# A change to a kernel

A Trainium2 kernel in Tile for eight cores. Each change is traced through the code before it is run; then its result is given, and at the end why.

## The inputs

From the reference program:

~~~python
kernel_name = 'mk_adj_resnorm_d2_adj_64_15752b'
def setup_float32(seed: int = 0):
    np.random.seed(seed)
    _w = jnp.asarray
    def _rec_inputs():
        import jax
        import jax.numpy as jnp
        _gk = jax.random.key(0)
        x = -0.0005207 + 1.001 * jax.random.normal(jax.random.fold_in(_gk, 1), (16, 1024, 64), jnp.float32)
        _w = (1.0 + jnp.arange(1024, dtype=jnp.float32)) ** -0.5
        _w = _w / _w.mean()
        _pij = jnp.clip(0.015625 * _w[:, None] * _w[None, :], 0.0, 1.0)
        _a = jax.random.uniform(jax.random.fold_in(_gk, 2), (1024, 1024)) < _pij
        _a = jnp.logical_or(_a, jnp.swapaxes(_a, -1, -2))
        _a = jnp.logical_or(_a, jnp.eye(1024, dtype=bool))
        _af = _a.astype(jnp.float32)
        _af = _af * jax.random.uniform(jax.random.fold_in(_gk, 3), (1024, 1024), jnp.float32, 0.05, 1)
        adj = _af
        return x, adj
    x, adj = _rec_inputs()
    def _L0_gnn_setup():
        import jax, jax.numpy as jnp
        import numpy as np
        B, N, C_IN, C_OUT = (16, 2048, 64, 64)
        key = jax.random.key(0)
        ks = jax.random.split(key, 7)
        scale = 1.0 / np.sqrt(C_IN)
        return {'x': jax.random.normal(ks[0], (B, N, C_IN), dtype=jnp.float32), 'adj': jax.random.uniform(ks[1], (N, N), dtype=jnp.float32), 'Wq': jax.random.normal(ks[2], (C_OUT, C_IN), dtype=jnp.float32) * scale, 'bq': jax.random.normal(ks[3], (C_OUT,), dtype=jnp.float32) * scale, 'Wk': jax.random.normal(ks[4], (C_OUT, C_IN), dtype=jnp.float32) * scale, 'bk': jax.random.normal(ks[5], (C_OUT,), dtype=jnp.float32) * scale, 'Wv': jax.random.normal(ks[6], (C_OUT, C_IN), dtype=jnp.float32) * scale}
    _L0_gnn_all = _L0_gnn_setup()
    _L0_gnn_in = {k: v for k, v in _L0_gnn_all.items() if k in ('Wq', 'bq', 'Wk', 'bk', 'Wv', )}
    del _L0_gnn_all
    def _L1_gnn_setup():
        import jax, jax.numpy as jnp
        import numpy as np
        B, N, IN_SIZE, K, OUT = (32, 2048, 64, 2, 64)
        NUM_MATRICES = 2 * K + 1
        key = jax.random.key(0)
        k1, k2, k3, k4 = jax.random.split(key, 4)
        inputs_and_state = jax.random.normal(k1, (B, N, IN_SIZE), dtype=jnp.float32)
        support0 = jax.random.uniform(k2, (N, N), dtype=jnp.float32) / N
        support1 = jax.random.uniform(k3, (N, N), dtype=jnp.float32) / N
        fan_in, fan_out = (IN_SIZE * NUM_MATRICES, OUT)
        std = 1.414 * np.sqrt(2.0 / (fan_in + fan_out))
        weight = jax.random.normal(k4, (fan_in, fan_out), dtype=jnp.float32) * std
        bias = jnp.zeros((OUT,), dtype=jnp.float32)
        return {'inputs_and_state': inputs_and_state, 'support0': support0, 'support1': support1, 'weight': weight, 'bias': bias}
    _L1_gnn_all = _L1_gnn_setup()
    _L1_gnn_in = {k: v for k, v in _L1_gnn_all.items() if k in ('weight', 'bias', )}
    del _L1_gnn_all
    return {
        "x": x,
        "adj": adj,
        "L0_gnn_Wq": _L0_gnn_in["Wq"],
        "L0_gnn_bq": _L0_gnn_in["bq"],
        "L0_gnn_Wk": _L0_gnn_in["Wk"],
        "L0_gnn_bk": _L0_gnn_in["bk"],
        "L0_gnn_Wv": _L0_gnn_in["Wv"],
        "L1_gnn_weight": _L1_gnn_in["weight"],
        "L1_gnn_bias": _L1_gnn_in["bias"],
    }
def setup_inputs():
    return {k: jnp.asarray(v).astype(jnp.bfloat16) for k, v in setup_float32(0).items()}
~~~

## The kernel

This version passes the check below.

~~~python
from concourse import mybir
import concourse.bass as bass
from concourse.masks import make_identity
F32 = mybir.dt.float32
BF = mybir.dt.bfloat16
ACT = mybir.ActivationFunctionType
ALU = mybir.AluOpType
AX = mybir.AxisListType
def input_shard_spec():
    return {"x": (("core_a", "core_b", "hbm"), None, None)}
def kernel(tc, ins, outs):
    nc = tc.nc
    E = mybir.EngineType
    with (
        tc.tile_pool(name="const", bufs=1) as cp,
        tc.tile_pool(name="data", bufs=1) as dp,
        tc.tile_pool(name="small", bufs=2) as sp,
        tc.tile_pool(name="psM", bufs=1, space=bass.MemoryType.PSUM) as psM,
    ):
        adjT = [dp.tile([128, 8, 4, 128], BF, name=f"adjT{half}") for half in range(2)]
        every = [dp.tile([128, 8, 512], BF, name=f"every{b}") for b in range(2)]
        with (
            tc.collective(replica_groups=[list(range(8))], shared_outs=[adjT[0][:], adjT[1][:], every[0][:], every[1][:]], sems=4) as cc,
            tc.manual_schedule(engines={E.PE, E.DVE, E.Activation, E.Pool}),
        ):
            body(tc, ins, outs, cc, cp, dp, sp, psM, adjT, every)
def body(tc, ins, outs, cc, cp, dp, sp, psM, adjT, every):
    nc = tc.nc
    x, adj = ins["x"], ins["adj"]
    wq, wk, bk, wv = (ins["L0_gnn_" + k] for k in ("Wq", "Wk", "bk", "Wv"))
    w1, b1 = ins["L1_gnn_weight"], ins["L1_gnn_bias"]
    out = outs[0]
    ident = cp.tile([128, 128], BF, name="ident")
    make_identity(nc, ident[:])
    x_sb = dp.tile([128, 2, 8, 64], BF, name="x_sb")
    wqk = cp.tile([64, 3, 64], BF, name="wqk")
    bk_sb = cp.tile([64, 1], BF, name="bk_sb")
    w1_sb = cp.tile([128, 5, 64], BF, name="w1_sb")
    bias_bc = cp.tile([128, 64], BF, name="bias_bc")
    adj_sb = dp.tile([128, 1024], BF, name="adj_sb")
    xv = x.rearrange("b (p t) c -> p b t c", t=8)
    nc.sync.dma_start(out=x_sb[:, 0], in_=xv[:, 0])
    nc.scalar.dma_start(out=wqk[:, 0, :], in_=wq[:, :])
    nc.scalar.dma_start(out=wqk[:, 1, :], in_=wk[:, :])
    nc.scalar.dma_start(out=bk_sb[:, 0:1], in_=bk[:].rearrange("(p f) -> p f", f=1))
    pid = nc.sync.partition_id()
    nc.sync.dma_start(out=adj_sb[:], in_=adj.rearrange("(p t) m -> p t m", t=8)[:, bass.ds(pid, 1), :].rearrange("p t m -> p (t m)"))
    nc.sync.dma_start(out=x_sb[:, 1], in_=xv[:, 1])
    nc.sync.dma_start(out=wqk[:, 2, :], in_=wv[:, :])
    nc.scalar.preload_act_table_set("natural_log_exp_and_others")
    w1v = w1.rearrange("(k c) o -> c k o", c=64)
    nc.gpsimd.dma_start(out=w1_sb[0:64], in_=w1v)
    nc.gpsimd.dma_start(out=w1_sb[64:128], in_=w1v)
    nc.gpsimd.dma_start(out=bias_bc[:], in_=b1[:].rearrange("(f c) -> f c", f=1).broadcast_to([128, 64]))
    cen = cp.tile([128, 128], BF, name="cen")
    nc.vector.memset(cen[:], 0.0)
    nc.vector.memset(cen[0:64, 0:64], -1.0 / 64)
    nc.vector.memset(cen[64:128, 64:128], -1.0 / 64)
    ones2 = cp.tile([128, 128], BF, name="ones2")
    nc.vector.memset(ones2[:], 0.0)
    nc.vector.memset(ones2[0:64, 0:64], 1.0 / 64)
    nc.vector.memset(ones2[64:128, 64:128], 1.0 / 64)
    onesblk = cp.tile([128, 2], BF, name="onesblk")
    nc.vector.memset(onesblk[:], 0.0)
    nc.vector.memset(onesblk[0:64, 0:1], 1.0 / 64)
    nc.vector.memset(onesblk[64:128, 1:2], 1.0 / 64)
    eps = cp.tile([128, 1], F32, name="eps")
    nc.vector.memset(eps[:], 1e-5)
    wvblk = cp.tile([128, 128], BF, name="wvblk")
    nc.vector.memset(wvblk[:], 0.0)
    w3blk = cp.tile([128, 3, 128], BF, name="w3blk")
    nc.vector.memset(w3blk[:], 0.0)
    nc.vector.tensor_add(cen[:], cen[:], ident[:])
    at = cp.tile([128, 128], BF, name="at")
    dvec = cp.tile([128, 1], F32, name="dvec")
    xt = [dp.tile([128, 512], BF, name=f"xt{b}") for b in range(2)]
    gt = [dp.tile([128, 1024], BF, name=f"gt{b}") for b in range(2)]
    v_sb = dp.tile([128, 8, 2, 64], BF, name="v_sb")
    negm = cp.tile([128, 16], F32, name="negm")
    ssum = cp.tile([128, 16], F32, name="ssum")
    rsum = cp.tile([128, 16], F32, name="rsum")
    Ex = dp.tile([128, 16, 1024], BF, name="Ex")
    us = dp.tile([128, 16, 64], BF, name="us")
    u_sb = dp.tile([128, 2, 8, 64], F32, name="u_sb")
    slot = dp.tile([128, 2, 512], BF, name="slot")
    P = {}
    def bank(tag, dtype=F32, shape=(128, 512)):
        return psM.tile(list(shape), dtype, name=tag)
    def transpose_x(b, pst):
        P["xt"] = pst
        for i in range(4):
            nc.tensor.transpose(pst[:, i, :], x_sb[:, b, 2 * i : 2 * i + 2, :].rearrange("p h c -> p (h c)"), ident[:])
    def xt_out(b):
        nc.vector.tensor_copy(xt[b][:], P["xt"][:].rearrange("a t p -> a (t p)"))
    def g_mm(b, h, psg):
        P["g", h] = psg
        nc.tensor.matmul(psg[:], lhsT=at[64 * h : 64 * h + 64, :], rhs=xt[b][64 * h : 64 * h + 64, :], start=True, stop=True)
    def g_out_act(b, h, lo, hi):
        nc.scalar.activation(gt[b][:, 512 * h + lo : 512 * h + hi], P["g", h][:, lo:hi], ACT.Identity, bias=dvec[:, 0:1])
    def g_out_dve(b, h, lo, hi):
        nc.vector.tensor_scalar(gt[b][:, 512 * h + lo : 512 * h + hi], P["g", h][:, lo:hi], dvec[:, 0:1], None, op0=ALU.add)
    def v_mm(b, tag):
        psv = P["v"] = bank(tag)
        for i in range(4):
            nc.tensor.matmul(psv[:, 128 * i : 128 * i + 128], lhsT=xt[b][:, 128 * i : 128 * i + 128], rhs=wvblk[:], start=True, stop=True, skip_group_check=True)
    def v_out(b):
        nc.scalar.copy(v_sb[:, :, b], P["v"][:].rearrange("p (t c) -> p t c", c=64))
    S = {}
    def s_mm(k):
        b, t = divmod(k, 8)
        S[k] = ps = psS.tile([128, 1024], F32, name="S")
        col = 512 * (t % 2) + 128 * (t // 2)
        for h in range(2):
            hs = slice(64 * h, 64 * h + 64)
            nc.tensor.matmul(ps[:, 512 * h : 512 * h + 512], lhsT=gt[b][hs, col : col + 128], rhs=xt[b][hs, :], start=True, stop=True)
    def s_max(k):
        nc.vector.tensor_reduce(negm[:, k : k + 1], S[k][:], axis=AX.X, op=ALU.max, negate=True)
    def s_exp(k):
        nc.scalar.activation(Ex[:, k, :], S[k][:], ACT.Exp, bias=negm[:, k : k + 1], accum_out=ssum[:, k : k + 1])
    with tc.tile_pool(name="ps0", bufs=1, space=bass.MemoryType.PSUM) as ps0:
        t0 = [ps0.tile([128, 4, 128], BF, name="b0"), *(ps0.tile([128, 512], F32, name=f"b{k}") for k in range(1, 6))]
        transpose_x(0, t0[0])
        xt_out(0)
        psw = t0[1]
        for h in range(2):
            hs = slice(64 * h, 64 * h + 64)
            nc.tensor.matmul(psw[hs, 0:128], lhsT=wqk[:, 1], rhs=wqk[:, 0].unsqueeze(1).broadcast_to([64, 2, 64]), start=True, stop=True, skip_group_check=True)
        nc.vector.tensor_copy(at[:], psw[:, 0:128])
        g_mm(0, 0, t0[4])
        g_mm(0, 1, t0[5])
        for h in range(2):
            hs = slice(64 * h, 64 * h + 64)
            nc.tensor.matmul(psw[hs, 192:193], lhsT=wqk[:, 0], rhs=bk_sb[:], start=True, stop=True, skip_group_check=True)
        nc.vector.tensor_copy(dvec[:], psw[:, 192:193])
        g_out_dve(0, 0, 0, 256)
        g_out_act(0, 1, 0, 256)
        g_out_dve(0, 0, 256, 512)
        def adj_block(half):
            pt = bank(("mm", "acc")[half], BF, (128, 4, 128))
            for t in range(4):
                nc.tensor.transpose(pt[:, t, :], adj_sb[:, 4 * half + t :: 8], ident[:])
            nc.scalar.copy(slot[:, half], pt[:].rearrange("m t n -> m (t n)"))
            if half == 0:
                g_out_act(0, 1, 256, 512)
            inc = cc.remote_dma_broadcast_einops(adjT[half][:].rearrange("m r t n -> m r (t n)"), slot[:, half], remote_sem=cc.sems[half], repeat="R p f -> S p R f")
            cc.wait_inc(cc.sems[half], inc, acquire=[adjT[half][:]])
        adj_block(0)
        for h in range(2):
            hs = slice(64 * h, 64 * h + 64)
            nc.tensor.matmul(psw[hs, 128:192], lhsT=wqk[:, 2], rhs=cen[0:64, 0:64], start=True, stop=True, skip_group_check=True)
        for h in range(2):
            hs = slice(64 * h, 64 * h + 64)
            nc.scalar.copy(wvblk[hs, hs], psw[hs, 128:192])
    psS_cm = tc.tile_pool(name="psS", bufs=3, space=bass.MemoryType.PSUM, reuse_waits="tile")
    psS = psS_cm.__enter__()
    s_mm(0)
    s_max(0)
    adj_block(1)
    s_mm(1)
    s_exp(0)
    v_mm(0, "mm")
    v_out(0)
    s_mm(2)
    w3 = cp.tile([128, 3, 64], F32, name="w3")
    w24 = cp.tile([128, 64], F32, name="w24")
    nc.gpsimd.tensor_add(w24[:], w1_sb[:, 2], w1_sb[:, 4])
    nc.gpsimd.tensor_add(w3[:, 0], w24[:], w24[:])
    nc.gpsimd.tensor_add(w3[:, 1], w1_sb[:, 1], w1_sb[:, 3])
    nc.gpsimd.tensor_sub(w3[:, 2], w1_sb[:, 0], w24[:])
    for h in range(2):
        hs = slice(64 * h, 64 * h + 64)
        nc.gpsimd.tensor_add(w3[hs, 2], w3[hs, 2], ident[hs, hs])
    w3m = cp.tile([128, 4], F32, name="w3m")
    bias_c = cp.tile([128, 64], BF, name="bias_c")
    def w3_means():
        nc.vector.tensor_reduce(w3m[:, 0:3], w3[:], axis=AX.X, op=ALU.add)
        nc.vector.tensor_reduce(w3m[:, 3:4], bias_bc[:], axis=AX.X, op=ALU.add)
        nc.vector.tensor_scalar_mul(w3m[:], w3m[:], 1.0 / 64)
        for k in range(3):
            for h in range(2):
                hs = slice(64 * h, 64 * h + 64)
                nc.gpsimd.tensor_scalar(w3blk[hs, k, hs], w3[hs, k], w3m[hs, k : k + 1], None, op0=ALU.subtract)
        nc.gpsimd.tensor_scalar(bias_c[:], bias_bc[:], w3m[:, 3:4], None, op0=ALU.subtract)
    ob = [dp.tile([128, 8, 64], BF, name=f"o{b}") for b in range(2)]
    biasb = bias_c[:].unsqueeze(1).broadcast_to([128, 8, 64])
    def w3_mm(dst, lhs, k, start):
        for i in range(4):
            nc.tensor.matmul(dst[:, 128 * i : 128 * i + 128], lhsT=lhs[:, 128 * i : 128 * i + 128], rhs=w3blk[:, k], start=start and i == 0, stop=False, skip_group_check=True)
    def a_blk(tn, tm):
        return adjT[tm // 4][:, tn, tm % 4, :]
    def u_mm(b, half, tag, part=None):
        if half == 0 and part != 1:
            P["u", b] = bank(tag)
        for tn in range(8) if part is None else range(4 * part, 4 * part + 4):
            for tm in range(4 * half, 4 * half + 4):
                nc.tensor.matmul(P["u", b][:, 64 * tn : 64 * tn + 64], lhsT=a_blk(tn, tm), rhs=v_sb[:, tm, b], start=tn == 0 and tm == 0, stop=tm == 7, skip_group_check=True)
    def u_out(b):
        nc.scalar.copy(u_sb[:, b].rearrange("p t c -> p (t c)"), P["u", b][:])
    def recip(lo, hi):
        nc.vector.reciprocal(rsum[:, lo:hi], ssum[:, lo:hi])
    def us_pool(k):
        nc.gpsimd.tensor_scalar(us[:, k], u_sb[:, k // 8, k % 8], rsum[:, k : k + 1], None, op0=ALU.mult)
    def hop(dst, rhs, tms, tns, start):
        for k, tn in enumerate(tns):
            for tm in tms:
                nc.tensor.matmul(dst[:, 64 * k : 64 * k + 64], lhsT=a_blk(tn, tm), rhs=rhs[:, tm], start=start and k == 0 and tm == 0, stop=tm == 7, skip_group_check=True)
    def ln2(b, pv, lo, hi):
        n = hi - lo
        sq2 = sp.tile([128, n, 64], F32, name=f"sq2_{n}")
        ss = sp.tile([128, n], F32, name=f"ss_{n}")
        l2 = sp.tile([128, n], F32, name=f"l2_{n}")
        rs2 = sp.tile([128, n], F32, name=f"rs2_{n}")
        pv = pv.rearrange("p (t c) -> p t c", c=64)
        nc.scalar.activation(sq2[:], pv, ACT.Square)
        yield
        nc.vector.tensor_reduce(ss[:], sq2[:], axis=AX.X, op=ALU.add)
        nc.scalar.activation(l2[:], ss[:], ACT.Ln, bias=eps[:, 0:1], scale=1.0 / 64)
        nc.scalar.activation(rs2[:], l2[:], ACT.Exp, scale=-0.5)
        yield
        nc.vector.tensor_tensor(ob[b][:, lo:hi], pv, rs2[:].unsqueeze(2).broadcast_to([128, n, 64]), op=ALU.mult)
        send(b, lo, hi)
        yield
    ov = out.rearrange("(r b) (p t) c -> b p r (t c)", b=2, t=8)
    def send(b, lo, hi):
        if hi < 8:
            return
        inc = cc.remote_dma_broadcast_einops(every[b][:], ob[b][:].rearrange("p t c -> p (t c)"), remote_sem=cc.sems[2 + b], repeat="R p f -> S p R f")
        cc.wait_inc(cc.sems[2 + b], inc, acquire=[every[b][:]])
    sq0 = dp.tile([128, 512], BF, name="sq0")
    lv0 = dp.tile([128, 512], F32, name="lv0")
    rs0 = dp.tile([128, 512], F32, name="rs0")
    xn0 = dp.tile([128, 512], BF, name="xn0")
    z20 = dp.tile([128, 8, 64], BF, name="z20")
    a0 = dp.tile([128, 8, 64], BF, name="a0")
    z20f = z20[:].rearrange("p t c -> p (t c)")
    a0f = a0[:].rearrange("p t c -> p (t c)")
    def av0(lo, hi):
        if lo == 0:
            P["acc0"] = bank("mm")
            nc.tensor.matmul(P["acc0"][:], lhsT=cen[:], rhs=xt[0][:], start=True, stop=False, skip_group_check=True)
        for k in range(lo, hi):
            for h in range(2):
                nc.tensor.matmul(P["acc0"][64 * h : 64 * h + 64, :], lhsT=us[:, k], rhs=Ex[:, k, 512 * h : 512 * h + 512], start=False, stop=k == 7, skip_group_check=True)
    def var0_mm():
        P["var0"] = bank("acc")
        nc.tensor.matmul(P["var0"][:], lhsT=ones2[:], rhs=sq0[:], start=True, stop=True)
    def rstd0_act():
        nc.scalar.activation(lv0[:], P["var0"][:], ACT.Ln, bias=eps[:, 0:1])
        nc.scalar.activation(rs0[:], lv0[:], ACT.Exp, scale=-0.5)
    def z20_mm():
        P["z20"] = bank("mm")
        w3_mm(P["z20"], xn0, 0, True)
    def a0_mm(part):
        if part == 0:
            P["a0"] = bank("acc")
            w3_mm(P["a0"], xn0, 1, True)
        hop(P["a0"][:, 256 * part : 256 * part + 256], z20, range(8), range(4 * part, 4 * part + 4), False)
    def y0_mm(part, tns=None):
        if part == 0:
            P["y0"] = bank("mm")
            nc.tensor.matmul(P["y0"][:], lhsT=ident[:], rhs=biasb, start=True, stop=False, skip_group_check=True)
            w3_mm(P["y0"], xn0, 2, False)
        for tn in tns or range(4):
            tn += 4 * part
            hop(P["y0"][:, 64 * tn : 64 * tn + 64], a0, range(8), [tn], False)
    def nop():
        pass
    def us_pools(lo, hi):
        for k in range(lo, hi):
            us_pool(k)
    fill = [
        (lambda: transpose_x(1, bank("acc", BF, (128, 4, 128))), nop, lambda: xt_out(1)),
        (lambda: (g_mm(1, 0, bank("mm")), v_mm(1, "acc")), lambda: v_out(1), lambda: g_out_dve(1, 0, 0, 512)),
        (lambda: u_mm(0, 0, "mm", 0), nop, nop),
        (lambda: (g_mm(1, 1, bank("acc")), u_mm(0, 0, "mm", 1)), lambda: g_out_act(1, 1, 0, 512), w3_means),
        (lambda: u_mm(1, 0, "acc"), nop, lambda: recip(0, 4)),
        (lambda: u_mm(0, 1, "mm"), lambda: u_out(0), nop),
        (lambda: u_mm(1, 1, "acc", 0), nop, lambda: (recip(4, 6), us_pools(0, 6))),
        (lambda: u_mm(1, 1, "acc", 1), lambda: u_out(1), lambda: (recip(6, 8), us_pools(6, 8))),
        (lambda: av0(0, 5), nop, nop),
        (lambda: av0(5, 8), lambda: nc.scalar.activation(sq0[:], P["acc0"][:], ACT.Square), nop),
        (var0_mm, rstd0_act, nop),
        (nop, nop, lambda: (nc.vector.tensor_tensor(xn0[:], P["acc0"][:], rs0[:], op=ALU.mult), recip(8, 10), us_pools(8, 10))),
        (z20_mm, nop, lambda: (nc.vector.tensor_copy(z20f, P["z20"][:]), recip(10, 11), us_pools(10, 11))),
        (lambda: a0_mm(0), nop, lambda: (recip(11, 12), us_pools(11, 12))),
        (lambda: a0_mm(1), lambda: nc.scalar.copy(a0f, P["a0"][:]), lambda: (recip(12, 14), us_pools(12, 14))),
        (lambda: y0_mm(0), nop, nop),
    ]
    for k in range(16):
        pe, act, dve = fill[k]
        pe()
        if k + 3 < 16:
            s_mm(k + 3)
        if k + 1 < 16:
            s_max(k + 1)
        dve()
        if k + 1 < 16:
            s_exp(k + 1)
        act()
    psS_cm.__exit__(None, None, None)
    with tc.tile_pool(name="psT", bufs=1, space=bass.MemoryType.PSUM, reuse_waits="tile") as psT:
        T = [psT.tile([128, 512], F32, name=f"t{k}") for k in range(6)]
        acc1 = [T[2], T[3]]
        psv, pz2, pz1, pz0 = T[4], T[5], T[0], T[1]
        def av1(k):
            for q in range(2):
                for h in range(2):
                    nc.tensor.matmul(acc1[q][64 * h : 64 * h + 64, 0:256], lhsT=us[:, k], rhs=Ex[:, k, 512 * h + 256 * q : 512 * h + 256 * q + 256], start=False, stop=k == 15, skip_group_check=True)
        for q in range(2):
            nc.tensor.matmul(acc1[q][:, 0:256], lhsT=cen[:], rhs=xt[1][:, 256 * q : 256 * q + 256], start=True, stop=False, skip_group_check=True)
        for k in range(8, 14):
            av1(k)
        for k in (14, 15):
            recip(k, k + 1)
            nc.vector.tensor_scalar(us[:, k], u_sb[:, 1, k - 8], rsum[:, k : k + 1], None, op0=ALU.mult)
            av1(k)
        y0_mm(1, range(0, 2))
        yc = dp.tile([128, 2, 256], BF, name="yc")
        sq = dp.tile([128, 2, 256], BF, name="sq")
        for q in range(2):
            nc.vector.tensor_copy(yc[:, 1 - q], acc1[1 - q][:, 0:256])
            nc.scalar.activation(sq[:, q], acc1[q][:, 0:256], ACT.Square)
        for i in range(4):
            nc.tensor.matmul(psv[:, 2 * i : 2 * i + 2], lhsT=sq[:, i // 2, 128 * (i % 2) : 128 * (i % 2) + 128], rhs=onesblk[:], start=True, stop=True, skip_group_check=True)
        ycf = yc[:].rearrange("p q n -> p (q n)")
        for k, pz in enumerate((pz2, pz1, pz0)):
            w3_mm(pz, ycf, k, True)
        y0_mm(1, range(2, 4))
        lnv = dp.tile([128, 8], F32, name="lnv")
        rstd = dp.tile([128, 8], F32, name="rstd")
        nc.scalar.activation(lnv[:], psv[:, 0:8], ACT.Ln, bias=eps[:, 0:1])
        nc.scalar.activation(rstd[:], lnv[:], ACT.Exp, scale=-0.5)
        l0 = ln2(0, P["y0"][:], 0, 8)
        next(l0)
        z2 = dp.tile([128, 8, 64], BF, name="z2")
        z1 = dp.tile([128, 8, 64], F32, name="z1")
        z0 = dp.tile([128, 8, 64], BF, name="z0")
        def z_out(dst, src, lo, hi):
            nc.vector.tensor_tensor(dst[:, lo:hi], src[:].rearrange("p (t c) -> p t c", c=64)[:, lo:hi], rstd[:, lo:hi].unsqueeze(2).broadcast_to([128, hi - lo, 64]), op=ALU.mult)
        z_out(z2, pz2, 0, 4)
        z_out(z2, pz2, 4, 8)
        pa = [T[2], T[3]]
        lo4, hi4 = range(4), range(4, 8)
        hop(pa[0], z2, lo4, lo4, True)
        hop(pa[1], z2, lo4, hi4, True)
        z_out(z1, pz1, 0, 8)
        hop(pa[0], z2, hi4, lo4, False)
        next(l0)
        a1 = dp.tile([128, 8, 64], BF, name="a1")
        def a1_out(g):
            nc.vector.tensor_tensor(a1[:, 4 * g : 4 * g + 4], pa[g][:, 0:256].rearrange("p (t c) -> p t c", c=64), z1[:, 4 * g : 4 * g + 4], op=ALU.add)
        a1_out(0)
        hop(pa[1], z2, hi4, hi4, False)
        a1_out(1)
        z_out(z0, pz0, 0, 8)
        next(l0)
        py = [T[4], T[5]]
        for g in range(2):
            nc.tensor.matmul(py[g][:, 0:256], lhsT=ident[:], rhs=bias_c[:].unsqueeze(1).broadcast_to([128, 4, 64]), start=True, stop=False, skip_group_check=True)
            hop(py[g], a1, lo4, (lo4, hi4)[g], False)
        l1 = [ln2(1, py[g][:, 0:256], 4 * g, 4 * g + 4) for g in range(2)]
        for g in range(2):
            nc.tensor.matmul(py[g][:, 0:256], lhsT=ident[:], rhs=z0[:, 4 * g : 4 * g + 4], start=False, stop=False, skip_group_check=True)
            hop(py[g], a1, hi4, (lo4, hi4)[g], False)
            next(l1[g])
        for _ in range(2):
            for g in range(2):
                next(l1[g])
    for b in range(2):
        nc.sync.dma_start(out=ov[b][:, 0:4], in_=every[b][:, 0:4])
        (nc.gpsimd if b == 0 else nc.scalar).dma_start(out=ov[b][:, 4:8], in_=every[b][:, 4:8])
~~~

## The check

Each version is built for the chip and then run in the instruction-level simulator with its race detector on. The run must end, and the outputs must be finite and agree with the reference within bounds. A version can fail by a data race, a semaphore race, a deadlock, NaN or inf, wrong values, a read of memory that it has not written, or a refusal by the build. The simulator fills memory that was never written with NaN and refuses most reads of bytes that still belong to an earlier tile. Tile gives a tile its slot at its first write; tiles of one tag take their slots in the order in which the code first writes them, while other ready work may be reordered; a deadlock over slots is found when the kernel is built. The race detector takes semaphore waits and drains, with what follows from them, as order. Queue order serves between TensorE's matmuls and transposes, except in the row-tile case below; on another engine it does not order a compute instruction's write after an earlier compute instruction's read, whatever the distance. It also counts as data races, when nothing orders them, two engines on one PSUM bank and 32-partition quadrant, reads included; two matmuls from different row tiles of one tiling mode into one bank and quadrant; and two Pool instructions in which different Q7 cores both read or both write the same 16 partitions, the cores being counted from each operand's start partition. A wait on an engine's compute instruction covers its earlier compute instructions. Most reads of SBUF or PSUM bytes last written under another tensor's name are refused, padding included.

## Change 1, to the kernel above

~~~diff
--- before.py
+++ after.py
@@ -1,5 +1,6 @@
 from concourse import mybir
 import concourse.bass as bass
+from concourse.libnrt import CoreAddress, get_dma_mask_from_physical, logical_to_physical_core_id
 from concourse.masks import make_identity
 F32 = mybir.dt.float32
 BF = mybir.dt.bfloat16
@@ -18,9 +19,9 @@
         tc.tile_pool(name="psM", bufs=1, space=bass.MemoryType.PSUM) as psM,
     ):
         adjT = [dp.tile([128, 8, 4, 128], BF, name=f"adjT{half}") for half in range(2)]
-        every = [dp.tile([128, 8, 512], BF, name=f"every{b}") for b in range(2)]
+        every = [dp.tile([128, 7, n], BF, name=f"every{k}") for k, n in enumerate((512, 256, 256))]
         with (
-            tc.collective(replica_groups=[list(range(8))], shared_outs=[adjT[0][:], adjT[1][:], every[0][:], every[1][:]], sems=4) as cc,
+            tc.collective(replica_groups=[list(range(8))], shared_outs=[adjT[0][:], adjT[1][:], *(e[:] for e in every)], sems=5) as cc,
             tc.manual_schedule(engines={E.PE, E.DVE, E.Activation, E.Pool}),
         ):
             body(tc, ins, outs, cc, cp, dp, sp, psM, adjT, every)
@@ -222,10 +223,20 @@
         yield
     ov = out.rearrange("(r b) (p t) c -> b p r (t c)", b=2, t=8)
     def send(b, lo, hi):
-        if hi < 8:
-            return
-        inc = cc.remote_dma_broadcast_einops(every[b][:], ob[b][:].rearrange("p t c -> p (t c)"), remote_sem=cc.sems[2 + b], repeat="R p f -> S p R f")
-        cc.wait_inc(cc.sems[2 + b], inc, acquire=[every[b][:]])
+        land = every[0 if b == 0 else 1 + lo // 4]
+        sem = cc.sems[2 + (0 if b == 0 else 1 + lo // 4)]
+        for arm in tc.SwitchCoreId(engines=[mybir.EngineType.Pool], n=128):
+            base, rank = arm.logical - arm.logical % 8, arm.logical % 8
+            phys = [logical_to_physical_core_id(base + r) for r in range(8)]
+            masks = [get_dma_mask_from_physical(phys[r], phys[0]) for r in range(8)]
+            to = CoreAddress.from_physical(phys[0])
+            if rank:
+                cc.remote_dma(land[:, rank - 1], ob[b][:, lo:hi].rearrange("p t c -> p (t c)"), remote_sem=sem, pid=to.pnc, routing_id=to.rid, dma_engine_mask=masks[rank])
+            else:
+                cc.wait_inc(sem, sum(m.bit_count() for m in masks[1:]), acquire=[land[:]])
+        cols = slice(64 * lo, 64 * hi)
+        nc.sync.dma_start(out=ov[b][:, 0:1, cols], in_=ob[b][:, lo:hi].rearrange("p t c -> p (t c)").unsqueeze(1))
+        nc.sync.dma_start(out=ov[b][:, 1:8, cols], in_=land[:])
     sq0 = dp.tile([128, 512], BF, name="sq0")
     lv0 = dp.tile([128, 512], F32, name="lv0")
     rs0 = dp.tile([128, 512], F32, name="rs0")
@@ -284,7 +295,7 @@
         (z20_mm, nop, lambda: (nc.vector.tensor_copy(z20f, P["z20"][:]), recip(10, 11), us_pools(10, 11))),
         (lambda: a0_mm(0), nop, lambda: (recip(11, 12), us_pools(11, 12))),
         (lambda: a0_mm(1), lambda: nc.scalar.copy(a0f, P["a0"][:]), lambda: (recip(12, 14), us_pools(12, 14))),
-        (lambda: y0_mm(0), nop, nop),
+        (nop, nop, nop),
     ]
     for k in range(16):
         pe, act, dve = fill[k]
@@ -314,7 +325,7 @@
             recip(k, k + 1)
             nc.vector.tensor_scalar(us[:, k], u_sb[:, 1, k - 8], rsum[:, k : k + 1], None, op0=ALU.mult)
             av1(k)
-        y0_mm(1, range(0, 2))
+        y0_mm(0)
         yc = dp.tile([128, 2, 256], BF, name="yc")
         sq = dp.tile([128, 2, 256], BF, name="sq")
         for q in range(2):
@@ -325,7 +336,7 @@
         ycf = yc[:].rearrange("p q n -> p (q n)")
         for k, pz in enumerate((pz2, pz1, pz0)):
             w3_mm(pz, ycf, k, True)
-        y0_mm(1, range(2, 4))
+        y0_mm(1)
         lnv = dp.tile([128, 8], F32, name="lnv")
         rstd = dp.tile([128, 8], F32, name="rstd")
         nc.scalar.activation(lnv[:], psv[:, 0:8], ACT.Ln, bias=eps[:, 0:1])
@@ -366,6 +377,3 @@
         for _ in range(2):
             for g in range(2):
                 next(l1[g])
-    for b in range(2):
-        nc.sync.dma_start(out=ov[b][:, 0:4], in_=every[b][:, 0:4])
-        (nc.gpsimd if b == 0 else nc.scalar).dma_start(out=ov[b][:, 4:8], in_=every[b][:, 4:8])
~~~

### Trace

1. Hunks, in order.
- Import: three core-address helpers.
- `every`: two tiles `[128, 8, 512]` become three tiles `[128, 7, n]` with n = 512, 256, 256, so slots for seven ranks. The collective goes from `sems=4` to `sems=5`.
- `send`: the `hi < 8` return and the broadcast go. Pool arms per core appear, with `cc.remote_dma` on ranks 1 to 7 and `cc.wait_inc` on rank 0. Two SP DMAs to `ov` follow.
- `fill[15]`: `y0_mm(0)` is removed.
- Tail: `y0_mm(1, range(0, 2))` becomes `y0_mm(0)`, and `y0_mm(1, range(2, 4))` becomes `y0_mm(1)`.
- End: the four output DMAs from `every` are removed.

2. Space. The old landing tiles took 2 × 8 × 512 × 2 = 16384 bytes per partition. The new ones take 7 × (512 + 256 + 256) × 2 = 14336, so SBUF use shrinks.

3. Indices in `send`. `ln2(0, ..., 0, 8)` calls `send(0, 0, 8)`, giving `every[0]` and `cc.sems[2]`. `ln2(1, ..., 0, 4)` gives `every[1 + 0]` and `cc.sems[3]`. `ln2(1, ..., 4, 8)` gives `every[2]` and `cc.sems[4]`. The adjacency uses sems 0 and 1, so all five are distinct. Source widths are 8·64 = 512 and 4·64 = 256, which match `land[:, rank - 1]`. Shapes and semaphore numbers agree.

4. Are the moved `y0_mm` calls still complete? `y0_mm(0)` allocates `P["y0"] = bank("mm")`, runs the bias matmul with `start=True`, adds `w3_mm(..., 2, False)` and then hops for tn 0 to 3. `y0_mm(1)` has `tns=None`, so `range(4)` plus 4 gives tn 4 to 7. Before the change the coverage was 0 to 3, then 4 to 5, then 6 to 7. Nothing is missing, and `l0 = ln2(0, P["y0"][:], 0, 8)` still comes later in the code.

5. Does the later allocation collide in PSUM? `psM` has tags `mm` and `acc`, one bank each, and `psT` has six, making eight. The previous `mm` tile is `P["z20"]`, last read by the DVE copy in `fill[12]`; no other `mm` tile appears between. `a0` is written by `nc.scalar.copy(a0f, P["a0"][:])` in `fill[14]`, ahead of the moved hops. The bank is not shared with an open accumulation group: `acc1` lies in `T[2]` and `T[3]`. On PE the first `start=True` clears bits only in its own bank and quadrants, as the PSUM page of the Trainium skill puts it for a first matmul. No fault here.

6. Is there a cycle of waits? Rank 0's Pool waits in `send(0, 0, 8)` for seven senders. On ranks 1 to 7 the arm only issues `cc.remote_dma`, which depends on that core's own `ob[0]`, written by DVE. Those cores need nothing from rank 0 after the adjacency exchange. Rank 0's Pool has no compute after the first `send`: the remaining Pool work is the two later sends. The PE, DVE and Activation work for batch 1 does not read `land`. The waits end.

7. Does the semaphore total fit? Rank 0 waits for `sum(m.bit_count() for m in masks[1:])`, and each sender passes `masks[rank]` as `dma_engine_mask`. That is consistent if each engine in the mask posts one increment, which is how the DMA page describes participating engines. How `cc.remote_dma` counts them is not printed, so this stays open, but no conflicting line is visible. Each semaphore is awaited once, for its full total, so a partial count from another transfer cannot meet it.

8. Are the two new SP DMAs ordered on rank 0? The first, `in_=ob[b][:, lo:hi]`, reads DVE's output tile after the `tensor_tensor` that writes it. The second, `in_=land[:]`, follows `cc.wait_inc(..., acquire=[land[:]])`, which names that tile. Tile's dependency tracking orders the SP read behind the Pool block. Destination rows 0:1 and 1:8 do not overlap, and `cols` separates the two batch 1 sends. Sender r lands at `rank - 1`, and `land[:]` goes to row r of `ov[b]`, so rank 3 uses slot 2, row 3. Rank 0's output is complete and correct.

9. What do the same SP DMAs do on ranks 1 to 7? They stand after the `for arm in tc.SwitchCoreId(...)` loop, at its indentation, so every core runs them. Take rank 3. Its arm takes `if rank:` and sends `ob` to `phys[0]`. All seven senders name `to = CoreAddress.from_physical(phys[0])`, so none of these `cc.remote_dma` writes has rank 3 as destination. Its `every[0]`, `every[1]` and `every[2]` get no byte from any printed line, as no compute instruction writes them either.

10. Rank 3 then runs `nc.sync.dma_start(out=ov[b][:, 1:8, cols], in_=land[:])`. The tiles are in pool `dp` with `bufs=1`, under their own names, so they do not reuse an earlier tile's slot; the bytes are simply never written. The simulator fills such bytes with NaN, and rows 1 to 7 of that core's `out` become NaN. The `acquire` line is in the `else` arm, so rank 3 executes no wait and nothing delivers data later.

11. Row 0 on rank 3 is also wrong: `out=ov[b][:, 0:1, cols], in_=ob[b]...` puts rank 3's own batches 6 and 7 where batches 0 and 1 belong. Rank 7, the last, does the same with batches 14 and 15. Only rank 0 has rows matching its slots.

12. Was this so before? The passing code used `remote_dma_broadcast_einops`, each core ran `cc.wait_inc` with `acquire=[every[b][:]]`, and each copied all eight ranks out. Every core held the full result. `input_shard_spec` names only `x`, and no printed line shards the output or says that only rank 0's copy is compared. If only that copy were compared, step 8 would carry the version through; the printed lines do not settle it.

13. Weighing. The moved matmuls, space, semaphore numbers and waits hold; the increment count is unshown. The certain event on every schedule is that seven of eight cores copy never-written `land` bytes, NaN in the simulator, into `out`. That precedes the finite but misplaced row 0 in weight, since the check asks first for finite outputs. The forecast is a failure with NaN in the outputs of ranks 1 to 7, with the reservation that a check confined to rank 0's copy would see none of it.

Verdict before the run: it produces NaN or inf (chance of passing: 38 in 100).

### Result

The version read memory that it had not written, or went out of bounds.

~~~text
concourse.bass_interp.WorkerFailure: Worker process crashed during simulation: 2 (exit code 1), 3 (exit code 1), 4 (exit code 1), 5 (exit code 1), 6 (exit code 1), 7 (exit code 1), 8 (exit code 1)
Worker 2 raised RuntimeError: Attempt to read data for sbuf tensor every0_108 (id: 8) accessed memory that's uninitialized
(The other workers' errors are in this exception's `raised`, and on stderr.)
~~~

## Trying a fix

Steps 9 and 10 found this. Seven workers, 2 to 8, stop, the one quoted at `every0_108`, the landing tile of `send(0, 0, 8)`; they are likely ranks 1 to 7. Both copies, and their repeats for `every1` and `every2`, must belong to rank 0's Pool arm.

~~~diff
--- before.py
+++ after.py
@@ -234,8 +234,8 @@
                 cc.remote_dma(land[:, rank - 1], ob[b][:, lo:hi].rearrange("p t c -> p (t c)"), remote_sem=sem, pid=to.pnc, routing_id=to.rid, dma_engine_mask=masks[rank])
             else:
+                cols = slice(64 * lo, 64 * hi)
                 cc.wait_inc(sem, sum(m.bit_count() for m in masks[1:]), acquire=[land[:]])
-        cols = slice(64 * lo, 64 * hi)
-        nc.sync.dma_start(out=ov[b][:, 0:1, cols], in_=ob[b][:, lo:hi].rearrange("p t c -> p (t c)").unsqueeze(1))
-        nc.sync.dma_start(out=ov[b][:, 1:8, cols], in_=land[:])
+                nc.gpsimd.dma_start(out=ov[b][:, 0:1, cols], in_=ob[b][:, lo:hi].rearrange("p t c -> p (t c)").unsqueeze(1))
+                nc.gpsimd.dma_start(out=ov[b][:, 1:8, cols], in_=land[:])
     sq0 = dp.tile([128, 512], BF, name="sq0")
     lv0 = dp.tile([128, 512], F32, name="lv0")
~~~

Only rank 0 now reads the landing tiles, and it does so behind its arm's announced count. The copies use Pool because the switch names only Pool. Ranks 1 to 7 leave `out` unwritten, so a comparison of every core's copy would fail. The count from the masks also stays untested, as do local DMAs inside the arms. No Pool compute follows the waits, so a deadlock is unlikely. Chance of passing: 66 in 100.

The patched version passed the check.

The pass confirms that confining the read of `land` to rank 0's arm cures the fault, and that the masks' count and local DMAs inside the arms hold in the simulator; the patched version was not run on a chip. It keeps the gather to rank 0 and gives up issuing the copies from SP. "must belong to rank 0's Pool arm" is too strong: the refusal asks only that no core read `land` where its bytes were never written, on whichever engine. The row 0 copy reads `ob`, which every core writes, so it was no part of the refused read; moving it keeps the other ranks' batches out of row 0 of their `out`.

## Why change 1 failed

The rule that decides, no read of unwritten SBUF, comes from the check; who writes `land` comes from the code. `cc.wait_inc` as called here declares a count and executes nothing, and the count padded at the join on the other arms carries no data. Before the change each core received the broadcast it copied.

On a chip the failing version would presumably copy whatever bytes stood in `land` into the other cores' `out`; whether that hurts depends on whether those copies are used (not run).

The trace in hindsight. Steps 9 and 10 found the real cause, but the predicted form was wrong: the read itself was refused, so no NaN reached an output.

False: step 6, "Rank 0's Pool waits in `send(0, 0, 8)`": `cc.wait_inc` as called here executes nothing and holds no engine. Step 10, "become NaN": the DMA's read stopped the run; and "executes no wait": a reader after the join has the padded wait. Step 12, "step 8 would carry the version through", and step 13, "would see none of it": the refusal does not depend on which copy is compared. Step 13's "copy never-written `land` bytes" into `out` is false as well, since the refused read copied nothing. Step 8 places the order in "the Pool block"; by the rule on `cc.wait_inc` it is the SP read of `land` itself that waits for the count.

Step 11's misplaced row 0 is absent from the patched version, where only rank 0 copies out. Its pass shows that rank 0's copy sufficed for the check. Step 7's increment count rested on unprinted code; the patched version keeps it and passes.

To carry over. When a broadcast to all cores becomes a gather to one, check that every core that still reads the landing buffer also still has it written; a wait padded at the join brings no data to the other cores.
